# A change to a kernel

A Trainium2 kernel in raw Bass. Each change is traced through the code before it is run; then its result is given, and at the end why.

## The inputs

The reference program's inputs, by name, type and shape:

~~~text
L0_attn_z: float32 [4, 1024, 128]
L0_attn_ln_scale: float32 [128]
L0_attn_ln_bias: float32 [128]
L0_attn_w_qkv: float32 [128, 384]
L0_attn_w_proj: float32 [128, 128]
L0_attn_b_proj: float32 [128]
L0_ffn_W_r: float32 [128, 128]
L0_ffn_W_k: float32 [128, 128]
L0_ffn_W_v: float32 [128, 128]
L0_ffn_mu_r: float32 [128]
L0_ffn_mu_k: float32 [128]
L1_attn_W_attn: float32 [128, 384]
L1_attn_W_proj: float32 [128, 128]
L1_ffn_Wg: float32 [8, 128]
L1_ffn_W1: float32 [8, 128, 512]
L1_ffn_b1: float32 [8, 512]
L1_ffn_W2: float32 [8, 512, 128]
L1_ffn_b2: float32 [8, 128]
~~~

## The kernel

This version passes the check below. Parts that the changes do not touch are left out, as marked.

~~~python
import concourse.bass as bass
from concourse import mybir
from contextlib import ExitStack
F32 = mybir.dt.float32
BF16 = mybir.dt.bfloat16
I32 = mybir.dt.int32
ALU = mybir.AluOpType
ACT = mybir.ActivationFunctionType
AX = mybir.AxisListType
P = 128
B, T, D, H, HD = 4, 1024, 128, 16, 8
NT = B * T // P
TB = T // P
EPS = 1e-5
ATT_SCALE = float(HD) ** -0.5
NPART = 3
ROWS = NPART * NPART * HD
KROWS = 96
HQ = 4
QUADS = B * H // HQ
LM = 64
PAIRS = H // 2
NPAIR = B * PAIRS
E, TOPK = 8, 2
CAP = int(round(TOPK * B * T * 1.05 / E))
# ... lines 26 to 28 left out
BANK = 512
class Link:
    def __init__(self, eng, sem, turn=None, per=0, start=0):
        self.eng, self.sem, self.turn, self.per, self.n = eng, sem, turn, per, start
    def __call__(self, ins):
        self.n += 1
        ins.then_inc(self.sem, 1)
        self.eng.wait_ge(self.sem, self.n if self.turn is None else self.turn * self.per + self.n)
    def end(self):
        assert self.n == self.per, self.n
def at(turn, per, k):
    return turn * per + k
def over_last(ap, n):
    return ap.unsqueeze(2).broadcast_to([ap.shape[0], ap.shape[1], n])
class Program:
    pass
def make(nc, ctx, ins):
# ... lines 46 to 49 left out
    g.sb = lambda name, shape, dt=F32: ctx.enter_context(nc.sbuf_tensor(name, shape, dt))
    sems = {}
    def sem(name):
        if name not in sems:
            sems[name] = ctx.enter_context(nc.semaphore(name))
        return sems[name]
    g.sem = sem
    g.dram = lambda name, shape, dt=F32: nc.dram_tensor(name, shape, dt, kind="Internal").ap()
    g.ps = ctx.enter_context(nc.psum_tensor("psum", [P, 8 * BANK], F32))
    g.bank = lambda k, n=1: g.ps[:, k * BANK:(k + n) * BANK]
    g.X = g.sb("x_res", [P, NT, D])
    g.XN = g.sb("x_norm", [P, NT, D])
    g.G = g.sb("gate_or_attn", [P, NT, D])
    g.ident = g.sb("ident", [P, P])
    g.wqkv0 = g.sb("wqkv0", [P, 3, P])
    g.wproj0 = g.sb("wproj0", [P, P])
    g.wrT = g.sb("wrT", [P, P])
    g.wkT = g.sb("wkT", [P, P])
    g.wvT = g.sb("wvT", [P, P])
    g.wqkv1 = g.sb("wqkv1", [P, 3 * P])
    g.wproj1 = g.sb("wproj1", [P, P])
    g.wgT = g.sb("wgT", [P, E])
    g.b1T = g.sb("b1T", [P, E * HC])
# ... lines 73 to 76 left out
    g.headmask = g.sb("headmask", [P, H])
    g.q_ops = g.dram("q_ops", [QUADS, HQ, ROWS + NPART, T], BF16)
    g.k_ops = g.dram("k_ops", [QUADS, HQ, ROWS, T], BF16)
    g.v_ops = g.dram("v_ops", [QUADS, P, HQ, TB * 2 * HD])
    g.av_out = g.dram("av_out", [QUADS, HQ, 2 * HD, T])
    g.x_disp = g.dram("x_disp", [E * CAP + ENTRIES, D])
    g.y_exp = g.dram("y_exp", [E * CAP, D])
    g.recs = g.dram("recs", [B, H, T])
    g.q1_keep = g.dram("q1_keep", [B, P, T])
    return g
def setup(g, ctx):
    nc, sem = g.nc, g.sem
    with ExitStack() as mem:
        raw = mem.enter_context(nc.sbuf_tensor("w_raw", [P, 3 * D], F32))
# ... lines 91 to 97 stand in the diff
            xin = g.x_in.rearrange("b (n p) d -> p (b n) d", p=P)
            for b in range(B):
                sp.dma_start(g.X[:, b * TB:(b + 1) * TB, :], xin[:, b * TB:(b + 1) * TB, :])\
                  .then_inc(sem("setup_moved"), 16)
            for i, w in enumerate((g.W_r, g.W_k, g.W_v)):
                sp.dma_start(wrkv[:, i, :], w[:, :]).then_inc(sem("w_loaded"), 16)
            sp.dma_start(wg[:, :], g.Wg[:, :]).then_inc(sem("w_loaded"), 16)
            sp.dma_start(b1raw[:, :], g.b1.rearrange("e (c p) -> (e c) p", p=P)).then_inc(sem("w_loaded"), 16)
            sp.dma_start(raw[:, :], g.w_qkv[:, :]).then_inc(sem("w_loaded"), 16)
            sp.dma_start(g.wproj0[:, :], g.w_proj[:, :]).then_inc(sem("setup_moved"), 16)
            sp.dma_start(g.wqkv1[:, :], g.W_attn[:, :]).then_inc(sem("setup_moved"), 16)
            sp.dma_start(g.wproj1[:, :], g.W_proj[:, :]).then_inc(sem("setup_moved"), 16)
            sp.dma_start(g.bproj[:, :], g.b_proj.rearrange("(a n) -> a n", a=1).broadcast_to([P, D]))\
              .then_inc(sem("setup_moved"), 16)
            for i, v in enumerate((g.ln_scale, g.ln_bias, g.mu_r, g.mu_k)):
# ... lines 113 to 127 stand in the diff
            link(nc.gpsimd.memset(g.ident[:, :], 0.0))
            nc.gpsimd.affine_select(out=g.ident[:, :], in_=g.ident[:, :], compare_op=ALU.not_equal, fill=1.0,
                                    base=0, pattern=[[-1, P]], channel_multiplier=1).then_inc(sem("ident_set"), 1)
            link(nc.gpsimd.memset(g.headmask[:, :], float(LM) / T))
            link(nc.gpsimd.affine_select(out=g.headmask[:, :], in_=g.headmask[:, :], compare_op=ALU.is_ge,
                                         fill=0.0, base=0, pattern=[[-HD, H]], channel_multiplier=1))
            link(nc.gpsimd.affine_select(out=g.headmask[:, :], in_=g.headmask[:, :], compare_op=ALU.is_ge,
                                         fill=0.0, base=HD - 1, pattern=[[HD, H]], channel_multiplier=-1))
            nc.gpsimd.memset(zeros[:, :], 0.0).then_inc(sem("zeros_set"), 1)
# ... lines 137 to 140 left out
        def _(dve):
            dve.wait_ge(sem("zeros_set"), 1)
            link = Link(dve, sem("dve_step"))
            link(nc.vector.reduce_sum(g.mask4[:, :], g.headmask[:, :].rearrange("p (j i) -> p i j", i=4), AX.X))
            nc.vector.tensor_scalar(g.mask4[:, :], g.mask4[:, :], float(T) / LM, None, ALU.mult)
            dve.wait_ge(sem("w_loaded"), 16 * 10)
            for c in range(3):
                nc.vector.tensor_copy(g.wqkv0[:, c, :], raw[:, :].rearrange("p (n c) -> p n c", c=3)[:, :, c])
            nc.vector.tensor_scalar(g.cols[:, 4:6], g.cols[:, 2:4], -1.0, 1.0, ALU.mult, ALU.add)
            dve.wait_ge(sem("wT_ready"), 1)
            for i, dst in enumerate((g.wrT, g.wkT, g.wvT)):
                nc.vector.tensor_copy(dst[:, :], g.ps[:, i * P:(i + 1) * P])
            nc.vector.tensor_copy(g.wgT[:, :], g.ps[:, 3 * P:3 * P + E])
            nc.vector.tensor_copy(g.b1T[:, :], g.bank(1)[:, 0:E * HC])
            g.dve_steps = link.n
        @block.tensor
        def _(pe):
            pe.wait_ge(sem("ident_set"), 1)
            pe.wait_ge(sem("w_loaded"), 16 * 10)
            for i in range(3):
                nc.tensor.transpose(g.ps[:, i * P:(i + 1) * P], wrkv[:, i, :], g.ident[:, :])
# ... lines 162 to 167 stand in the diff
        sb = lambda name, shape, dt=F32: mem.enter_context(nc.sbuf_tensor(name, shape, dt))
        sm = sb("a_small", [P, 8, TB])
        xc = sb("a_xc", [P, TB, D])
        sq = sb("a_sq", [P, TB, D])
        xnb = sb("a_xnb", [P, TB, D])
        znb = sb("a_znb", [P, TB, D])
        xnT = sb("a_xnT", [P, T + 1])
        znT = sb("a_znT", [P, T])
        xrT = sb("a_xrT", [P, T])
        xkT = sb("a_xkT", [P, T])
        tmp = sb("a_tmp", [P, T])
        tmp2 = sb("a_tmp2", [P, T])
        res = [sb(f"a_res{c}", [P, T]) for c in "qk"]
        part = [[sb(f"a_{c}{i}", [P, T], BF16) for i in range(NPART)] for c in "qk"]
        vs = sb("a_vs", [P, H, TB, 2 * HD])
        rg = sb("a_rg", [P, T])
        ka = sb("a_ka", [P, T])
        kaT = sb("a_kaT", [P, T])
        pr = sb("a_pr", [P, T])
        sg = sb("a_sg", [P, T])
# ... lines 188 to 223 stand in the diff
                    nc.vector.scalar_tensor_tensor(dst[:, :], xnT[:, 1:T + 1], g.cols[:, 2 + j:3 + j], tmp[:, :],
                                                   ALU.mult, ALU.add).then_inc(sem("a_shifted"), 1)
                    dve.wait_ge(sem("a_shifted"), at(b, 2, j + 1))
                for j, src in enumerate((D2, D3)):
# ... lines 228 to 250 stand in the diff
                pool.wait_ge(sem("a_var"), at(b, 2, 2))
                nc.gpsimd.tensor_tensor(r28, v28, g.eps_pow[:, :], ALU.pow).then_inc(sem("a_rstd"), 1)
                pool.wait_ge(sem("a_xn"), at(b, 1, 1))
# ... lines 254 to 336 stand in the diff
MAXES = 64
ITEMS = MAXES + 1
LATE = 4
LEAD = 8
MAX_BANKS = 3
E_RING = 6
def layer0_attention(g):
    nc, sem = g.nc, g.sem
    with ExitStack() as mem:
        sb = lambda name, shape, dt=F32: mem.enter_context(nc.sbuf_tensor(name, shape, dt))
        q = [sb(f"b_q{c}", [KROWS, HQ, T], BF16) for c in range(SLOTS)]
        k = [sb(f"b_k{c}", [KROWS, HQ, T], BF16) for c in range(SLOTS)]
        v = [sb(f"b_v{c}", [P, HQ * P + 2 * HD]) for c in range(SLOTS)]
        ex = sb("b_exp_ring", [P, E_RING, 2, BANK])
        acc = sb("b_acc", [P, 2, BANK])
        mx = sb("b_mx", [P, MAXES])
        m = sb("b_m", [P, HQ * TB])
# ... lines 354 to 359 stand in the diff
    last_quad = lambda j, c: isinstance(j, int) and j * SLOTS + c == QUADS - 1
    beyond = lambda j, c: isinstance(j, int) and j * SLOTS + c >= QUADS
    through = lambda u: ITEMS + (u + 1 + LEAD) * ITEMS // UNITS
    def items(j, c, lo, hi):
        for n in range(lo, hi):
            cc, i = c + n // ITEMS, n % ITEMS
            if beyond(j, cc):
                if not beyond(j, cc - 1) and i == 0:
                    yield ITEMS * cc, cc - 1, None
            elif i == LATE:
# ... lines 370 to 373 left out
    with nc.Block() as block:
        @block.vector
        def _(dve):
            for c in range(SLOTS):
                nc.vector.memset(q[c][64:KROWS, :, :], 0.0)
                nc.vector.memset(k[c][64:KROWS, :, :], 1.0)
                nc.vector.memset(v[c][:, HQ * P:], 0.0).then_inc(sem("b_rows_set"), 1)
            nc.vector.memset(credit[:, 4:5], 0.0).then_inc(sem("b_exp_done"), 2)
            def item(j, n, c, block):
# ... lines 383 to 385 left out
                if block is not None:
                    if (n % ITEMS, block) == (LATE + 1, LATE) and isinstance(j, int) and j * SLOTS + c == 0:
                        nc.vector.memset(credit[:, 5:6], 0.0).then_inc(sem("b_max_done"), 1)
                    nc.vector.reduce_max(mx[:, block:block + 1], bank, AX.X)\
                      .then_inc(sem("b_max_done"), 1)
                    if block == MAXES - 1:
                        dve.wait_ge(sem("b_max_done"), count)
                        nc.vector.reduce_max(m[:, :],
                                             mx[:, :].rearrange("p (n a) -> p n a", a=2), AX.X)\
# ... lines 395 to 397 left out
                mT = bank[0:HQ * TB, 0:P]
                if not (isinstance(j, int) and j * SLOTS + c == 0):
                    dve.wait_ge(sem("b_m_loaded"), val(j, 16 * NPART, c, 0))
                link = Link(dve, sem("b_dve"), j, 3 * SLOTS, 3 * c)
                link(nc.vector.tensor_scalar(neg[:, 0, :], mT, -1.0, None, ALU.mult))
                link(nc.vector.scalar_tensor_tensor(neg_rest[:, :], mT, -1.0, neg[:, 0, :], ALU.mult, ALU.subtract))
                link(nc.vector.tensor_copy(neg[:, 1, :], neg_rest[:, :]))
                nc.vector.tensor_tensor(neg[:, 2, :], neg_rest[:, :], neg[:, 1, :], ALU.subtract)\
# ... lines 406 to 416 left out
        def _(act):
            def evacuate(j, half):
                act.wait_ge(sem("b_av"), val(j, GROUPS, 0, TB * (half + 1) + 3))
                s = half % 2
                act.wait_ge(sem(f"b_stored{s}"), val(j, 16 * HQ, 0, 16 * HQ * (half // 2 + 1)))
# ... lines 422 to 442 left out
        def _(pe):
            def item(j, n, c, block):
# ... lines 445 to 456 left out
                nc.tensor.matmul(g.bank(n % MAX_BANKS), q[s][:, h, t * P:(t + 1) * P],
                                 k[s][:, h, half * BANK:(half + 1) * BANK], start=True, stop=True)\
                  .then_inc(sem("b_max_scores"), counts)
            def times_v(j, c, group):
# ... lines 461 to 465 left out
                for h in range(HQ):
                    e = ex[:, (n + h // 2) % E_RING, h % 2, :]
                    last = nc.tensor.matmul(g.ps[32 * h:32 * h + 32, 3 * BANK:4 * BANK],
                                            v[s][:, h * P + kb * 2 * HD:h * P + kb * 2 * HD + 32], e,
                                            start=(kb == 0), stop=(kb == TB - 1))
                last.then_inc(sem("b_av"), 1)
            def quad(j, c, carry, flush):
                s = c % SLOTS
                for u in range(UNITS):
                    n = UNITS * c + u
                    half, kb, pair = u // 16, u // 2 % TB, u % 2
                    if u == 0:
                        pe.wait_ge(sem("b_m_loaded"), val(j, 16 * NPART, c, 16 * NPART))
                    todo = list(items(j, c, through(u - 1), through(u)))
                    pe.wait_ge(sem("b_exp_done"), val(j, UNITS, 0, n + 1))
                    for i in range(2):
                        h = 2 * pair + i
                        last = nc.tensor.matmul(g.bank(4 + 2 * (u % 2) + i), k[s][:, h, kb * P:(kb + 1) * P],
                                                q[s][:, h, half * BANK:(half + 1) * BANK], start=True, stop=True)
# ... lines 485 to 494 left out
                    times_v(j, c, GROUPS - 1)
            pe.wait_ge(sem("b_rows_set"), SLOTS)
            for it in items(0, 0, 0, through(-1)):
                item(0, *it)
            with pe.Fori(0, LOOPED) as j:
                for c in range(SLOTS):
                    quad(j, c, c > 0, c == SLOTS - 1)
            for c in range(SLOTS + 1):
# ... lines 503 to 508 stand in the diff
                nc.gpsimd.memset(credit[:, 2 + s:3 + s], 0.0).then_inc(sem(f"b_stored{s}"), 16 * HQ)
        @block.sync
        def _(sp):
            def load(quad, c):
                one = bass.ds(quad, 1)
                sp.dma_start(q[c][0:ROWS + NPART, :, :], g.q_ops[one, :, :, :].rearrange("a h r t -> (a r) h t"))\
                  .then_inc(sem(f"b_loaded{c}"), 16)
                sp.dma_start(k[c][0:ROWS, :, :], g.k_ops[one, :, :, :].rearrange("a h r t -> (a r) h t"))\
                  .then_inc(sem(f"b_loaded{c}"), 16)
                sp.dma_start(v[c][:, 0:HQ * P], g.v_ops[one, :, :, :].rearrange("a p h n -> (a p) (h n)"))\
                  .then_inc(sem(f"b_loaded{c}"), 16)
            def store_maxima(j, c):
                n = ITEMS * (c + 1) + (1 if last_quad(j, c) else LATE + 1)
                sp.wait_ge(sem("b_max_done"), j * (SLOTS * ITEMS) + n)
                for i in range(NPART):
                    dst = q[c % SLOTS][ROWS + i:ROWS + i + 1, :, :].rearrange("r h (t x) -> r (h t) x", x=P)
                    sp.dma_start(dst, neg[:, i, :]).then_inc(sem("b_m_loaded"), 16)
            def store_half(j, c, half):
                sp.wait_ge(sem("b_acc"), val(j, 2, c, half + 1 + 1))
                for h in range(HQ):
                    dst = g.av_out[bass.ds(j * SLOTS + c, 1), h, :, half * BANK:(half + 1) * BANK]
                    sp.dma_start(dst.rearrange("a r t -> (a r) t"), acc[32 * h:32 * h + 2 * HD, half, :])\
                      .then_inc(sem(f"b_stored{half}"), 16)
            def quad(j, c):
                store_half(j, c, 0)
                if not last_quad(j, c):
                    store_maxima(j, c + 1)
                store_half(j, c, 1)
                if not beyond(j, c + SLOTS):
                    sp.wait_ge(sem("b_av"), val(j, GROUPS, c, GROUPS + 3))
                    load(j * SLOTS + (c + SLOTS), c)
            sp.wait_ge(sem("b_rows_set"), SLOTS)
# ... lines 541 to 546 stand in the diff
            for c in range(SLOTS + 1):
# ... lines 548 to 572 stand in the diff
    nc, sem = g.nc, g.sem
    g.LG = g.sb("logits", [P, NT, E])
    g.KS = g.sb("k_softmax", [P, NPAIR, LM])
    g.KB = g.sb("k_blocks", [P, NPAIR, P])
    g.NV = g.sb("nv", [P, NPAIR + WIDE, HD])
    g.KL = g.sb("kl_sums", [P, B, LM])
    g.CW = g.sb("choice_weight", [P, TOPK, NT])
    g.gates = g.sb("r_gates", [P, NT, E])
    g.gx = g.sb("r_gx", [P, NT, E])
    g.oh = g.sb("r_onehot", [P, TOPK, NT, E])
    g.rsum = g.sb("r_sum", [P, NT])
    g.fold = g.sb("r_fold", [P, TOPK * NT, 6])
# ... lines 585 to 587 left out
    g.iint = g.sb("r_iota_int", [P, E + TOPK * NT], I32)
    g.iof = g.sb("r_iota", [P, E + TOPK * NT])
    with ExitStack() as mem:
        sb = lambda name, shape, dt=F32: mem.enter_context(nc.sbuf_tensor(name, shape, dt))
# ... lines 592 to 598 left out
        xc = sb("c_xc", [P, TB, D])
        xnb = sb("c_xnb", [P, TB, D])
# ... lines 601 to 606 left out
        qlm = sb("c_qlm", [P, H, LM])
# ... lines 608 to 610 left out
        enT = sb("c_enT", [P, TB, H * LM])
# ... lines 612 to 616 left out
    D0, D1, D2, D3 = (g.bank(2 * i, 2) for i in range(4))
    s8, mu8, ss8, v8, rstd8, kmx, ksum, krec = (sm[:, i, :] for i in range(8))
    tiles = lambda ap: ap.rearrange("p (n c) -> p n c", c=P)
    KPS = g.ps[:, 0:PAIRS * LM].rearrange("p (n c) -> p n c", c=LM)
    LGPS = g.bank(1)[:, 0:TB * E]
    NVPS = g.ps[:, 0:4 * LM].rearrange("p (i n) -> p i n", i=4)
    NORM_LINKS = 6
    with nc.Block() as block:
        @block.vector
        def _(dve):
            def router(part):
                link = Link(dve, sem("dve_step"), start=g.dve_steps)
# ... lines 629 to 658 left out
            def norm(n, part):
                mine = bass.ds(n * TB, TB)
                link = Link(dve, sem("c_norm"), n, NORM_LINKS, (0, 0, 1, 4, 5, 6)[part])
                if part == 0:
                    dve.wait_ge(sem("c_s"), at(n, 1, 1))
                    nc.vector.tensor_tensor(t1[:, :, :], tiles(D0), g.XN[:, mine, :], ALU.add).then_inc(sem("c_t1"), 1)
                    dve.wait_ge(sem("c_t1"), at(n, 1, 1))
                if part == 1:
                    link(nc.vector.tensor_tensor(t1[:, :, :], t1[:, :, :], g.G[:, mine, :], ALU.mult))
                    if not isinstance(n, int):
                        dve.wait_ge(sem("c_x_kept"), n)
                    nc.vector.tensor_tensor(xb[:, :, :], g.X[:, mine, :], t1[:, :, :], ALU.add).then_inc(sem("c_x"), 1)
                    dve.wait_ge(sem("c_x"), at(n, 1, 1))
                if part == 2:
                    link(nc.vector.reduce_sum(s8, xb[:, :, :], AX.X))
                    link(nc.vector.tensor_scalar(mu8, s8, 1.0 / D, None, ALU.mult))
                    link(nc.vector.tensor_tensor(xc[:, :, :], xb[:, :, :], over_last(mu8, D), ALU.subtract))
                if part == 3:
                    link(nc.vector.tensor_tensor(t1[:, :, :], xc[:, :, :], xc[:, :, :], ALU.mult))
                if part == 4:
                    link(nc.vector.reduce_sum(ss8, t1[:, :, :], AX.X))
                    nc.vector.tensor_scalar(v8, ss8, 1.0 / D, EPS, ALU.mult, ALU.add).then_inc(sem("c_var"), 1)
                if part == 5:
                    dve.wait_ge(sem("c_rstd"), at(n, 1, 1))
                    if not isinstance(n, int):
                        dve.wait_ge(sem("c_xT_ps"), n)
                        dve.wait_ge(sem("c_xn_kept"), n)
                    nc.vector.tensor_tensor(xnb[:, :, :], xc[:, :, :], over_last(rstd8, D), ALU.mult)\
                      .then_inc(sem("c_xn"), 1)
            def batch(b, more):
                link = Link(dve, sem("c_dve"), b, 6)
# ... lines 690 to 701 left out
                nc.vector.tensor_tensor(kx[:, :, :], KPS, over_last(kmx, LM), ALU.subtract).then_inc(sem("c_kx"), 1)
                for p in range(PAIRS):
                    dve.wait_ge(sem("c_n_ps"), at(b, PAIRS, p + 1))
                    nc.vector.reduce_max(nm[:, p:p + 1], (D1, D2)[p % 2], AX.X, negate=True).then_inc(sem("c_nm"), 1)
                    if p == 0:
# ... lines 707 to 709 left out
                        nc.vector.tensor_tensor(g.KS[:, bass.ds(b * PAIRS, PAIRS), :], ke[:, :, :],
                                                over_last(krec, LM), ALU.mult).then_inc(sem("c_K"), 1)
                        dve.wait_ge(sem("c_zeroed"), 2)
                        for i in range(2):
                            half = slice(LM * i, LM * i + LM)
                            nc.vector.tensor_tensor(g.KB[half, bass.ds(b * PAIRS, PAIRS), half], ke[half, :, :],
                                                    over_last(krec[half, :], LM), ALU.mult).then_inc(sem("c_K"), 1)
# ... lines 717 to 726 left out
                for r in range(2):
                    for i in range(2):
                        half = slice(LM * i, LM * i + LM)
                        src = g.bank(1)[half, r * P:(r + 1) * P].rearrange("p (j c) -> p j c", j=4)
                        c = (2 * r + i) * HD
                        dst = g.NV[half, bass.ds(b * PAIRS, PAIRS), :].rearrange("p (j r) d -> p j r d", r=2)
# ... lines 733 to 748 left out
        def _(pool):
            nc.gpsimd.memset(credit[:, 0:1], 0.0).then_inc(sem("c_q_kept"), 16)
            nc.gpsimd.memset(credit[:, 1:2], 0.0).then_inc(sem("c_nv_kept"), 4)
            def rstd(n):
                pool.wait_ge(sem("c_var"), at(n, 1, 1))
                nc.gpsimd.tensor_tensor(rstd8, v8, g.eps_pow[:, :], ALU.pow).then_inc(sem("c_rstd"), 1)
            rstd(0)
            nc.gpsimd.memset(g.KB[:, :, :], 0.0).then_inc(sem("c_zeroed"), 1)
            nc.gpsimd.memset(g.NV[:, NPAIR:, :], 0.0).then_inc(sem("c_zeroed"), 1)
            link = Link(pool, sem("pool_step"), start=g.pool_steps)
# ... lines 759 to 769 left out
        def _(act):
            def keep_x(n):
                act.wait_ge(sem("c_x"), at(n, 1, 1))
                act.activation(g.X[:, bass.ds(n * TB, TB), :], xb[:, :, :], ACT.Copy).then_inc(sem("c_x_kept"), 1)
            def keep_xn(n):
                act.wait_ge(sem("c_xn"), at(n, 1, 1))
                act.activation(g.XN[:, bass.ds(n * TB, TB), :], xnb[:, :, :], ACT.Copy).then_inc(sem("c_xn_kept"), 1)
            def batch(b, more):
                act.wait_ge(sem("c_xT_ps"), at(b, 1, 1))
                act.activation(xT[:, :], D0, ACT.Copy).then_inc(sem("c_xT"), 1)
                act.wait_ge(sem("c_q_ps"), at(b, 1, 1))
                act.wait_ge(sem("c_q_kept"), at(b, 16, 16))
                act.activation(qT[:, :], D1, ACT.Copy).then_inc(sem("c_qT"), 1)
                act.wait_ge(sem("c_k_ps"), at(b, 1, 1))
                act.activation(kT[:, :], D2, ACT.Copy).then_inc(sem("c_kT"), 1)
                act.wait_ge(sem("c_v_ps"), at(b, 1, 1))
                act.activation(v1[:, :, :], tiles(D3), ACT.Copy).then_inc(sem("c_v"), 1)
                act.wait_ge(sem("c_lg"), at(b, 1, 1))
                act.activation(g.LG[:, bass.ds(b * TB, TB), :], LGPS.rearrange("p (n e) -> p n e", e=E), ACT.Copy)\
                   .then_inc(sem("c_lg_kept"), 1)
                act.wait_ge(sem("c_kx"), at(b, 1, 1))
                act.activation(ke[:, :, :], kx[:, :, :], ACT.Exp).then_inc(sem("c_ke"), 1)
                def transposed_out(p):
                    act.wait_ge(sem("c_enT_ps"), at(b, PAIRS, p + 1))
                    act.activation(enT[:, :, p * P:(p + 1) * P], tiles(D3), ACT.Copy).then_inc(sem("c_enT"), 1)
                for p in range(PAIRS):
                    act.wait_ge(sem("c_nm"), at(b, PAIRS, p + 1))
                    if p >= 2:
                        act.wait_ge(sem("c_enT_ps"), at(b, PAIRS, p - 1))
                    act.activation(en[:, p % 2, :], (D1, D2)[p % 2], ACT.Exp, bias=nm[:, p:p + 1],
                                   accum_out=nden[:, p:p + 1]).then_inc(sem("c_en"), 1)
                    if p >= 1:
                        transposed_out(p - 1)
                    if p == 4 and more:
                        keep_x(b + 1)
                    if p == 2 and not more:
                        act.wait_ge(sem("r_gx"), 1)
                        act.activation(g.gates[:, :, :], g.gx[:, :, :], ACT.Exp).then_inc(sem("r_exp"), 1)
                transposed_out(PAIRS - 1)
                if more:
                    keep_xn(b + 1)
# ... lines 811 to 816 left out
        def _(pe):
            def project(n):
                pe.wait_ge(sem("c_oT"), at(n, 1, 1))
                rows_times(nc, D0, oT, g.wproj0[:, :]).then_inc(sem("c_s"), 1)
            def batch(b, more):
# ... lines 822 to 827 left out
                wide(nc, D1, g.wqkv1[:, 0:P], xT[:, :]).then_inc(sem("c_q_ps"), 1)
                wide(nc, D2, g.wqkv1[:, P:2 * P], xT[:, :]).then_inc(sem("c_k_ps"), 1)
                rows_times(nc, D3, xT, g.wqkv1[:, 2 * P:3 * P]).then_inc(sem("c_v_ps"), 1)
                rows_times(nc, g.bank(1), xT, g.wgT[:, :]).then_inc(sem("c_lg"), 1)
# ... lines 832 to 880 left out
        def _(sp):
            def load(b):
# ... lines 883 to 885 left out
                src = g.recs[bass.ds(b, 1), :, :].rearrange("a h t -> (a h) t").unsqueeze(1).broadcast_to([H, HD, T])
                sp.dma_start(den[:, :], src).then_inc(sem("c_av"), 16)
# ... lines 888 to 892 left out
            for i, (lo, hi) in enumerate(parts):
                for b in range(lo, hi):
                    src = g.av_out[b * 4:b * 4 + 4, :, HD, :].rearrange("q h (c t) -> (q h) c t", t=P)
                    sp.dma_start(dens[:, b, :], src).then_inc(sem(f"c_dens{i}"), 16)
# ... lines 897 to 913 left out
def inverse_and_routing(g):
    nc, sem = g.nc, g.sem
# ... lines 916 to 919 left out
    with ExitStack() as mem:
        sb = lambda name, shape, dt=F32: mem.enter_context(nc.sbuf_tensor(name, shape, dt))
        A = sb("i_a", [P, NPAIR, P])
        X = sb("i_x", [P, NPAIR, P])
# ... lines 924 to 937 left out
    with nc.Block() as block:
        @block.gpsimd
        def _(pool):
            link = Link(pool, sem("pool_step"), start=g.pool_steps)
            nc.gpsimd.memset(z[:, NPAIR:, :], 0.0).then_inc(sem("i_wm"), 1)
# ... lines 943 to 954 left out
            flat = lambda ap: ap.rearrange("p k n -> p (k n)")
# ... lines 956 to 974 left out
        def _(dve):
# ... lines 976 to 979 left out
            for half in halves:
                nc.vector.tensor_copy(eye2[half, :], g.ident[half, half]).then_inc(sem("i_eyes"), 1)
            for i, f in enumerate((7.0, 15.0, 13.0)):
                nc.vector.tensor_scalar(eyes[:, i, :], g.ident[:, :], f, None, ALU.mult).then_inc(sem("i_eyes"), 1)
            dve.wait_ge(sem("i_eyes"), 5)
            link = Link(dve, sem("dve_step"), start=g.dve_steps)
# ... lines 986 to 989 left out
            nc.vector.tensor_tensor(AQ[:, :, LM:P], eye2[:, :].unsqueeze(1).broadcast_to([P, NPAIR, LM]),
                                    over_last(den[:, :], LM), ALU.mult).then_inc(sem("i_den"), 1)
# ... lines 992 to 999 left out
            with dve.Fori(0, ITERS) as it:
                for stage in range(2):
                    for n in range(NG):
                        dve.wait_ge(sem("i_mm"), at(it, MM0, stage * NG + n + 1))
# ... lines 1004 to 1012 left out
        def _(act):
# ... lines 1014 to 1026 left out
            with act.Fori(0, ITERS) as it:
                for n in range(NG):
                    act.wait_ge(sem("i_mm"), at(it, MM0, 2 * NG + n + 1))
# ... lines 1030 to 1033 left out
            act.wait_ge(sem("i_act"), AC * (ITERS + 1))
# ... lines 1035 to 1039 left out
            act.activation(z[:, 0:NPAIR, :], firsts, ACT.Copy).then_inc(sem("i_z_out"), 1)
# ... lines 1041 to 1044 left out
            for r in range(2):
                for i, half in enumerate(halves):
                    c = 16 * r + HD * i
                    act.activation(wm[half, :, r, c:c + HD], w[half, :, r, :], ACT.Copy).then_inc(sem("i_wm"), 1)
        @block.tensor
        def _(pe):
# ... lines 1051 to 1071 left out
            pe.wait_ge(sem("i_act"), NG)
# ... lines 1073 to 1076 left out
            with pe.Fori(0, ITERS) as it:
                for n in range(NG):
                    pe.wait_ge(sem("i_act"), at(it, AC, 2 * n + 2))
                    pe.wait_ge(sem("i_dve"), at(it, DV, 2 * NG + n + 1))
# ... lines 1081 to 1085 left out
                for n in range(NG):
                    pe.wait_ge(sem("i_dve"), at(it, DV, DV + NG + n + 1))
# ... lines 1088 to 1100 left out
def layer1_attention(g):
    nc, sem = g.nc, g.sem
    QS = 4
    with ExitStack() as mem:
        sb = lambda name, shape, dt=F32: mem.enter_context(nc.sbuf_tensor(name, shape, dt))
# ... lines 1106 to 1126 left out
    with nc.Block() as block:
# ... lines 1128 to 1136 left out
        def _(dve):
            nc.vector.memset(sums[:, :, :], 0.0).then_inc(sem("f_sums"), 1)
            dve.wait_ge(sem("f_sums"), 1)
            for r in range(2):
                for i in range(2):
                    c = 16 * r + HD * i
                    nc.vector.memset(sums[LM * i:LM * i + LM, r, c:c + HD], 1.0).then_inc(sem("f_sums"), 1)
# ... lines 1144 to 1146 left out
            def step(b, t, own, before):
                if own:
# ... lines 1149 to 1151 left out
                    nc.vector.reduce_max(mh[:, s, :], ps, AX.X).then_inc(sem("f_max"), 1)
# ... lines 1153 to 1245 left out
XT = -(-CAP // P)
LASTROWS = CAP - (XT - 1) * P
CHUNKS = [(i * CAP // 3, (i + 1) * CAP // 3) for i in range(3)]
def experts(g):
    nc, sem = g.nc, g.sem
    with ExitStack() as mem:
        sb = lambda name, shape, dt=F32: mem.enter_context(nc.sbuf_tensor(name, shape, dt))
# ... lines 1253 to 1264 left out
    rows = lambda t: P if t < XT - 1 else LASTROWS
    with nc.Block() as block:
        @block.sync
        def _(sp):
            def load(j, c):
                one = bass.ds(j * 2 + c, 1)
                flat = lambda ap: ap.rearrange("a p n -> (a p) n")
# ... lines 1272 to 1278 left out
                sp.dma_start(w1[c][:, :], flat(g.W1[one, :, :])).then_inc(sem(s), 16)
# ... lines 1280 to 1282 left out
            def store(j, c):
                sp.wait_ge(sem("e_y"), ex(j, 3, c, 3))
                first = (j * 2 + c) * CAP
                sp.dma_start(g.y_exp[bass.ds(first, (XT - 1) * P), :].rearrange("(t p) d -> p t d", p=P),
                             y[c][:, 0:XT - 1, :]).then_inc(sem(f"e_stored{c}"), 16)
                sp.dma_start(g.y_exp[bass.ds(first + (XT - 1) * P, LASTROWS), :], y[c][0:LASTROWS, XT - 1, :])\
                  .then_inc(sem(f"e_stored{c}"), 16)
# ... lines 1290 to 1295 left out
            for c in range(2):
                store(E // 2 - 1, c)
                sp.wait_ge(sem(f"e_stored{c}"), 32 * (E // 2 + 1))
# ... lines 1299 to 1303 left out
        def _(dve):
            with dve.Fori(0, E // 2) as j:
                for c in range(2):
                    nc.vector.tensor_copy(b1[c][:, :], g.b1T[:, bass.ds((j * 2 + c) * HC, HC)]).then_inc(sem("e_b1"), 1)
# ... lines 1308 to 1366 left out
def combine(g):
    nc, sem = g.nc, g.sem
    with ExitStack() as mem:
        sb = lambda name, shape, dt=F32: mem.enter_context(nc.sbuf_tensor(name, shape, dt))
# ... lines 1371 to 1373 left out
    with nc.Block() as block:
# ... lines 1375 to 1383 left out
        def _(dve):
            link = Link(dve, sem("dve_step"), start=g.dve_steps)
            def finish(b):
# ... lines 1387 to 1390 left out
                nc.vector.tensor_tensor(g.X[:, s, :], g.X[:, s, :], f[:, s, :], ALU.add).then_inc(sem("g_x"), 1)
            for b in range(B):
# ... lines 1393 to 1396 left out
                nc.vector.tensor_tensor(f[:, s, :], yk[:, 0, s, :], yk[:, 1, s, :], ALU.add).then_inc(sem("g_f"), 1)
# ... lines 1398 to 1408 left out
        def _(sp):
            dst = g.out.rearrange("b (n p) d -> p (b n) d", p=P)
            for b in range(B):
                s = slice(b * TB, (b + 1) * TB)
                sp.wait_ge(sem("g_x"), b + 1)
                sp.dma_start(dst[:, s, :], g.X[:, s, :]).then_inc(sem("out_stored"), 16)
# ... lines 1415 to 1441 left out
    for i, (shape, dtype) in enumerate(_OUTS):
# ... lines 1443 to 1448 left out
~~~

## The check

Each version is built for the chip and then run in the instruction-level simulator with its race detector on. The run must end, and the outputs must be finite and agree with the reference within bounds. A version can fail by a data race, a semaphore race, a deadlock, NaN or inf, wrong values, a read of memory that it has not written, or a refusal by the build. The simulator fills memory that was never written with NaN and refuses most reads of bytes that still belong to an earlier tile.

## Change 1, to the kernel above

~~~diff
--- before.py
+++ after.py
@@ -91,7 +91,7 @@
         wrkv = mem.enter_context(nc.sbuf_tensor("wrkv_raw", [P, 3, D], F32))
         wg = mem.enter_context(nc.sbuf_tensor("wg_raw", [E, D], F32))
         b1raw = mem.enter_context(nc.sbuf_tensor("b1_raw", [E * HC, P], F32))
-        zeros = mem.enter_context(nc.sbuf_tensor("zeros", [P, 2048], F32))
+        zeros = mem.enter_context(nc.sbuf_tensor("zeros", [P, NPART * T // 2], F32))
     with nc.Block() as block:
         @block.sync
         def _(sp):
@@ -113,15 +113,10 @@
                 sp.dma_start(g.cols[:, i:i + 1], v.rearrange("(p a) -> p a", a=1))\
                   .then_inc(sem("w_loaded"), 16)
             sp.wait_ge(sem("zeros_set"), 1)
-            rows = E * CAP
-            flat = g.x_disp[0:rows, :].rearrange("(q r) d -> q (r d)", q=E * 5)
-            for i in range(0, CAP * D // 5, 2048):
-                n = min(2048, CAP * D // 5 - i)
-                sp.dma_start(flat[:, i:i + n], zeros[0:E * 5, 0:n]).then_inc(sem("setup_moved"), 16)
             sp.dma_start(g.q_ops.rearrange("q h r t -> (q h) r t")[:, ROWS:ROWS + NPART, :],
                          zeros[0:QUADS * HQ, 0:NPART * T // 2].bitcast(BF16).rearrange("p (r t) -> p r t", r=NPART))\
               .then_inc(sem("setup_moved"), 16)
-            sp.wait_ge(sem("setup_moved"), 16 * (B + 4 + 1 + -(-(CAP * D // 5) // 2048)))
+            sp.wait_ge(sem("setup_moved"), 16 * (B + 4 + 1))
         @block.gpsimd
         def _(pool):
             link = Link(pool, sem("pool_step"))
@@ -162,6 +157,25 @@
             nc.tensor.transpose(g.ps[:, 3 * P:3 * P + E], wg[:, :], g.ident[0:E, 0:E])
             nc.tensor.transpose(g.bank(1)[:, 0:E * HC], b1raw[:, :], g.ident[0:E * HC, 0:E * HC])\
               .then_inc(sem("wT_ready"), 1)
+def rows_times(nc, dst, lhs, rhs):
+    n = rhs.shape[1]
+    for t in range(TB):
+        last = nc.tensor.matmul(dst[:, t * n:(t + 1) * n], lhs[:, t * P:(t + 1) * P], rhs, start=True, stop=True)
+    return last
+def wide(nc, dst, lhs, rhs):
+    for j in range(T // BANK):
+        last = nc.tensor.matmul(dst[:, j * BANK:(j + 1) * BANK], lhs, rhs[:, j * BANK:(j + 1) * BANK],
+                                start=True, stop=True)
+    return last
+def fold(link, nc, tmp, dst, src, op):
+    n = src.shape[1]
+    link(nc.gpsimd.tensor_tensor(tmp[:, 0:n, 0:4], src[:, :, 0:4], src[:, :, 4:8], op))
+    link(nc.gpsimd.tensor_tensor(tmp[:, 0:n, 4:6], tmp[:, 0:n, 0:2], tmp[:, 0:n, 2:4], op))
+    link(nc.gpsimd.tensor_tensor(dst.unsqueeze(2), tmp[:, 0:n, 4:5], tmp[:, 0:n, 5:6], op))
+ITERS = 6
+GR = 4
+NG = NPAIR // GR
+WIDE = P // HD
 def layer0_inputs(g):
     nc, sem = g.nc, g.sem
     with ExitStack() as mem:
@@ -188,36 +202,43 @@
     D0, D1, D2, D3 = (g.bank(2 * i, 2) for i in range(4))
     tiles = lambda ap: ap.rearrange("p (n c) -> p n c", c=P)
     s8, mu8, ss8, v8, rstd8, t8, v28, r28 = (sm[:, i, :] for i in range(8))
-    STORES = 2 * NPART * NPART + 1
-    def turn_over(eng, b):
-        eng.wait_ge(sem("a_stored"), at(b, 16 * STORES, 16 * STORES))
-        eng.wait_ge(sem("a_gate"), at(b, 1, 1))
-        eng.wait_ge(sem("a_xn_kept"), at(b, 1, 1))
+    NORM_LINKS = 7
+    def all_batches(eng, batch):
+        batch(0, False, True)
+        with eng.Fori(1, B - 1) as b:
+            batch(b, True, True)
+        batch(B - 1, True, False)
     with nc.Block() as block:
         @block.vector
         def _(dve):
-            nc.vector.memset(xnT[:, 0:1], 0.0)
-            nc.vector.memset(vs[:, :, :, HD:2 * HD], 1.0).then_inc(sem("a_const"), 1)
-            dve.wait_ge(sem("a_const"), 1)
-            with dve.Fori(0, B) as b:
-                link = Link(dve, sem("a_dve"), b, 9)
-                x = g.X[:, bass.ds(b * TB, TB), :]
-                link(nc.vector.reduce_sum(s8, x, AX.X))
-                link(nc.vector.tensor_scalar(mu8, s8, 1.0 / D, None, ALU.mult))
-                link(nc.vector.tensor_tensor(xc[:, :, :], x, over_last(mu8, D), ALU.subtract))
-                link(nc.vector.tensor_tensor(sq[:, :, :], xc[:, :, :], xc[:, :, :], ALU.mult))
-                link(nc.vector.reduce_sum(ss8, sq[:, :, :], AX.X))
-                nc.vector.tensor_scalar(v8, ss8, 1.0 / D, EPS, ALU.mult, ALU.add).then_inc(sem("a_var"), 1)
-                dve.wait_ge(sem("a_rstd"), at(b, 2, 1))
-                nc.vector.tensor_tensor(xnb[:, :, :], xc[:, :, :], over_last(rstd8, D), ALU.mult)\
-                  .then_inc(sem("a_xn"), 1)
-                link(nc.vector.tensor_tensor(t8, rstd8, rstd8, ALU.mult))
-                link(nc.vector.tensor_tensor(t8, t8, ss8, ALU.mult))
-                nc.vector.tensor_scalar(v28, t8, 1.0 / D, EPS, ALU.mult, ALU.add).then_inc(sem("a_var"), 1)
-                dve.wait_ge(sem("a_rstd"), at(b, 2, 2))
-                dve.wait_ge(sem("a_xn"), at(b, 1, 1))
-                nc.vector.tensor_tensor(znb[:, :, :], xnb[:, :, :], over_last(r28, D), ALU.mult)\
-                  .then_inc(sem("a_zn"), 1)
+            def norm(n, part, before=True):
+                link = Link(dve, sem("a_norm"), n, NORM_LINKS, (0, 3, 5, 7)[part])
+                x = g.X[:, bass.ds(n * TB, TB), :]
+                if part == 0:
+                    link(nc.vector.reduce_sum(s8, x, AX.X))
+                    link(nc.vector.tensor_scalar(mu8, s8, 1.0 / D, None, ALU.mult))
+                    link(nc.vector.tensor_tensor(xc[:, :, :], x, over_last(mu8, D), ALU.subtract))
+                elif part == 1:
+                    link(nc.vector.tensor_tensor(sq[:, :, :], xc[:, :, :], xc[:, :, :], ALU.mult))
+                    link(nc.vector.reduce_sum(ss8, sq[:, :, :], AX.X))
+                    nc.vector.tensor_scalar(v8, ss8, 1.0 / D, EPS, ALU.mult, ALU.add).then_inc(sem("a_var"), 1)
+                elif part == 2:
+                    if before:
+                        dve.wait_ge(sem("a_T_ps"), n * 2)
+                        dve.wait_ge(sem("a_xn_kept"), n)
+                    dve.wait_ge(sem("a_rstd"), at(n, 2, 1))
+                    nc.vector.tensor_tensor(xnb[:, :, :], xc[:, :, :], over_last(rstd8, D), ALU.mult)\
+                      .then_inc(sem("a_xn"), 1)
+                    link(nc.vector.tensor_tensor(t8, rstd8, rstd8, ALU.mult))
+                    link(nc.vector.tensor_tensor(t8, t8, ss8, ALU.mult))
+                    nc.vector.tensor_scalar(v28, t8, 1.0 / D, EPS, ALU.mult, ALU.add).then_inc(sem("a_var"), 1)
+                else:
+                    dve.wait_ge(sem("a_rstd"), at(n, 2, 2))
+                    dve.wait_ge(sem("a_xn"), at(n, 1, 1))
+                    nc.vector.tensor_tensor(znb[:, :, :], xnb[:, :, :], over_last(r28, D), ALU.mult)\
+                      .then_inc(sem("a_zn"), 1)
+            def batch(b, before, more):
+                link = Link(dve, sem("a_dve"), b, 2)
                 dve.wait_ge(sem("a_xnT"), at(b, 1, 1))
                 for j, dst in enumerate((xrT, xkT)):
                     link(nc.vector.tensor_scalar(tmp[:, :], xnT[:, 0:T], g.cols[:, 4 + j:5 + j], None, ALU.mult))
@@ -228,23 +249,40 @@
                     dve.wait_ge(sem("a_part1"), at(b, 2, j + 1))
                     nc.vector.tensor_tensor(res[j][:, :], src, part[j][0][:, :], ALU.subtract)\
                       .then_inc(sem("a_res"), 1)
+                if more:
+                    norm(b + 1, 0)
                 for j in range(2):
                     dve.wait_ge(sem("a_part2"), at(b, 2, j + 1))
+                    if before and j == 0:
+                        dve.wait_ge(sem("a_stored2"), b * (16 * 2 * NPART))
                     nc.vector.tensor_tensor(part[j][2][:, :], res[j][:, :], part[j][1][:, :], ALU.subtract)\
                       .then_inc(sem("a_part3"), 1)
+                if more:
+                    norm(b + 1, 1)
                 dve.wait_ge(sem("a_relu"), at(b, 1, 1))
                 nc.vector.tensor_tensor(kaT[:, :], ka[:, :], ka[:, :], ALU.mult).then_inc(sem("a_kact"), 1)
+                if more:
+                    norm(b + 1, 2)
                 dve.wait_ge(sem("a_sigr"), at(b, 1, 1))
                 dve.wait_ge(sem("a_kv"), at(b, 1, 1))
+                if before:
+                    dve.wait_ge(sem("a_gate"), b)
                 nc.vector.tensor_tensor(pr[:, :], rg[:, :], D3, ALU.mult).then_inc(sem("a_prod"), 1)
+                if more:
+                    norm(b + 1, 3)
                 dve.wait_ge(sem("a_prod"), at(b, 1, 1))
                 dve.wait_ge(sem("a_sigp"), at(b, 1, 1))
                 nc.vector.tensor_tensor(g.G[:, bass.ds(b * TB, TB), :], tiles(pr[:, :]), tiles(sg[:, :]), ALU.mult)\
                   .then_inc(sem("a_gate"), 1)
                 link.end()
-                turn_over(dve, b)
+            for part_ in range(4):
+                norm(0, part_, before=False)
+            nc.vector.memset(xnT[:, 0:1], 0.0).then_inc(sem("a_const"), 1)
+            dve.wait_ge(sem("a_const"), 2)
+            all_batches(dve, batch)
         @block.gpsimd
         def _(pool):
+            nc.gpsimd.memset(vs[:, :, :, HD:2 * HD], 1.0).then_inc(sem("a_const"), 1)
             with pool.Fori(0, B) as b:
                 pool.wait_ge(sem("a_var"), at(b, 2, 1))
                 nc.gpsimd.tensor_tensor(rstd8, v8, g.eps_pow[:, :], ALU.pow).then_inc(sem("a_rstd"), 1)
@@ -254,83 +292,85 @@
                 nc.gpsimd.tensor_tensor(g.XN[:, bass.ds(b * TB, TB), :], xnb[:, :, :],
                                         g.bproj[:, :].unsqueeze(1).broadcast_to([P, TB, D]), ALU.add)\
                   .then_inc(sem("a_xn_kept"), 1)
-                turn_over(pool, b)
         @block.scalar
         def _(act):
-            with act.Fori(0, B) as b:
+            def batch(b, before, more):
                 act.wait_ge(sem("a_T_ps"), at(b, 2, 1))
                 act.activation(xnT[:, 1:T + 1], D0, ACT.Copy).then_inc(sem("a_xnT"), 1)
                 act.wait_ge(sem("a_T_ps"), at(b, 2, 2))
                 act.activation(znT[:, :], D1, ACT.Identity, bias=g.cols[:, 1:2], scale=g.cols[:, 0:1])\
                    .then_inc(sem("a_znT"), 1)
                 for j, src in enumerate((D2, D3)):
+                    if before and j == 0:
+                        act.wait_ge(sem("a_stored0"), b * (16 * 2 * NPART))
                     act.wait_ge(sem("a_qk"), at(b, 2, j + 1))
                     act.activation(part[j][0][:, :], src, ACT.Copy).then_inc(sem("a_part1"), 1)
+                if before:
+                    act.wait_ge(sem("a_stored1"), b * (16 * 2 * NPART))
                 for j in range(2):
                     act.wait_ge(sem("a_res"), at(b, 2, j + 1))
                     act.activation(part[j][1][:, :], res[j][:, :], ACT.Copy).then_inc(sem("a_part2"), 1)
+                act.wait_ge(sem("a_kk"), at(b, 1, 1))
+                act.activation(ka[:, :], D2, ACT.Relu).then_inc(sem("a_relu"), 1)
                 act.wait_ge(sem("a_v"), at(b, 1, 1))
+                if before:
+                    act.wait_ge(sem("a_v_stored"), b * 16)
                 act.activation(vs[:, :, :, 0:HD].rearrange("p h n d -> p n h d"),
                                D0.rearrange("p (n h d) -> p n h d", h=H, d=HD), ACT.Copy).then_inc(sem("a_vs"), 1)
-                act.wait_ge(sem("a_kk"), at(b, 1, 1))
-                act.activation(ka[:, :], D2, ACT.Relu).then_inc(sem("a_relu"), 1)
                 act.wait_ge(sem("a_r"), at(b, 1, 1))
                 act.activation(rg[:, :], D1, ACT.Sigmoid).then_inc(sem("a_sigr"), 1)
                 act.wait_ge(sem("a_prod"), at(b, 1, 1))
                 act.activation(sg[:, :], pr[:, :], ACT.Sigmoid).then_inc(sem("a_sigp"), 1)
-                turn_over(act, b)
+            all_batches(act, batch)
         @block.tensor
         def _(pe):
-            def rows_times(dst, lhs, rhs):
-                for t in range(TB):
-                    last = nc.tensor.matmul(dst[:, t * P:(t + 1) * P], lhs[:, t * P:(t + 1) * P], rhs,
-                                            start=True, stop=True)
-                return last
-            def wide(dst, lhs, rhs):
-                for j in range(T // BANK):
-                    last = nc.tensor.matmul(dst[:, j * BANK:(j + 1) * BANK], lhs, rhs[:, j * BANK:(j + 1) * BANK],
-                                            start=True, stop=True)
-                return last
-            with pe.Fori(0, B) as b:
-                pe.wait_ge(sem("a_xn"), at(b, 1, 1))
-                for t in range(TB):
-                    last = nc.tensor.transpose(D0[:, t * P:(t + 1) * P], xnb[:, t, :], g.ident[:, :])
-                last.then_inc(sem("a_T_ps"), 1)
-                pe.wait_ge(sem("a_zn"), at(b, 1, 1))
-                for t in range(TB):
-                    last = nc.tensor.transpose(D1[:, t * P:(t + 1) * P], znb[:, t, :], g.ident[:, :])
-                last.then_inc(sem("a_T_ps"), 1)
+            def transposes(n, before=True):
+                for dst, src, ready, out in ((D0, xnb, "a_xn", "a_vs"), (D1, znb, "a_zn", "a_sigr")):
+                    pe.wait_ge(sem(ready), at(n, 1, 1))
+                    if before:
+                        pe.wait_ge(sem(out), n)
+                    for t in range(TB):
+                        last = nc.tensor.transpose(dst[:, t * P:(t + 1) * P], src[:, t, :], g.ident[:, :])
+                    last.then_inc(sem("a_T_ps"), 1)
+            def batch(b, before, more):
                 pe.wait_ge(sem("a_znT"), at(b, 1, 1))
-                wide(D2, g.wqkv0[:, 0, :], znT[:, :]).then_inc(sem("a_qk"), 1)
-                wide(D3, g.wqkv0[:, 1, :], znT[:, :]).then_inc(sem("a_qk"), 1)
+                wide(nc, D2, g.wqkv0[:, 0, :], znT[:, :]).then_inc(sem("a_qk"), 1)
+                if before:
+                    pe.wait_ge(sem("a_prod"), b)
+                wide(nc, D3, g.wqkv0[:, 1, :], znT[:, :]).then_inc(sem("a_qk"), 1)
                 pe.wait_ge(sem("a_xnT"), at(b, 1, 1))
-                rows_times(D0, znT, g.wqkv0[:, 2, :]).then_inc(sem("a_v"), 1)
-                pe.wait_ge(sem("a_shifted"), at(b, 2, 1))
-                rows_times(D1, xrT, g.wrT[:, :]).then_inc(sem("a_r"), 1)
+                rows_times(nc, D0, znT, g.wqkv0[:, 2, :]).then_inc(sem("a_v"), 1)
                 pe.wait_ge(sem("a_shifted"), at(b, 2, 2))
                 pe.wait_ge(sem("a_res"), at(b, 2, 1))
-                wide(D2, g.wkT[:, :], xkT[:, :]).then_inc(sem("a_kk"), 1)
+                wide(nc, D2, g.wkT[:, :], xkT[:, :]).then_inc(sem("a_kk"), 1)
+                rows_times(nc, D1, xrT, g.wrT[:, :]).then_inc(sem("a_r"), 1)
                 pe.wait_ge(sem("a_kact"), at(b, 1, 1))
                 pe.wait_ge(sem("a_res"), at(b, 2, 2))
-                rows_times(D3, kaT, g.wvT[:, :]).then_inc(sem("a_kv"), 1)
-                turn_over(pe, b)
+                rows_times(nc, D3, kaT, g.wvT[:, :]).then_inc(sem("a_kv"), 1)
+                if more:
+                    transposes(b + 1)
+            transposes(0, before=False)
+            all_batches(pe, batch)
         @block.sync
         def _(sp):
-            with sp.Fori(0, B) as b:
-                def store(ops, j, i, rows):
-                    for r in rows:
-                        dst = ops[bass.ds(b * (H // HQ), H // HQ), :, r * HD:(r + 1) * HD, :]
-                        sp.dma_start(dst.rearrange("q h d t -> (q h) d t"), part[j][i][:, :])\
-                          .then_inc(sem("a_stored"), 16)
-                for i, name in ((0, "a_part1"), (1, "a_part2"), (2, "a_part3")):
-                    sp.wait_ge(sem(name), at(b, 2, 2))
-                    store(g.q_ops, 0, i, [NPART * i + j for j in range(NPART)])
-                    store(g.k_ops, 1, i, [NPART * j + i for j in range(NPART)])
+            def batch(b, before, more):
+                for i in range(NPART):
+                    sp.wait_ge(sem(f"a_part{i + 1}"), at(b, 2, 2))
+                    for j, ops in enumerate((g.q_ops, g.k_ops)):
+                        for m in range(NPART):
+                            r = NPART * i + m if j == 0 else NPART * m + i
+                            dst = ops[bass.ds(b * (H // HQ), H // HQ), :, r * HD:(r + 1) * HD, :]
+                            sp.dma_start(dst.rearrange("q h d t -> (q h) d t"), part[j][i][:, :])\
+                              .then_inc(sem(f"a_stored{i}"), 16)
                 sp.wait_ge(sem("a_vs"), at(b, 1, 1))
+                sp.wait_ge(sem("a_const"), 2)
                 sp.dma_start(g.v_ops[bass.ds(b * (H // HQ), H // HQ), :, :, :].rearrange("q p h n -> p q h n"),
                              vs[:, :, :, :].rearrange("p (q h) n c -> p q h (n c)", q=H // HQ))\
-                  .then_inc(sem("a_stored"), 16)
-            sp.wait_ge(sem("a_stored"), 16 * STORES * B)
+                  .then_inc(sem("a_v_stored"), 16)
+            all_batches(sp, batch)
+            for i in range(NPART):
+                sp.wait_ge(sem(f"a_stored{i}"), 16 * 2 * NPART * B)
+            sp.wait_ge(sem("a_v_stored"), 16 * B)
 SLOTS = 3
 UNITS = 32
 GROUPS = UNITS // 2
@@ -354,6 +394,7 @@
         credit = sb("b_credit", [P, 6])
         neg_rest = sb("b_neg_rest", [HQ * TB, P])
         neg = sb("b_neg", [HQ * TB, NPART, P], BF16)
+        zeros = sb("b_zeros", [E * 5, 2048])
     AV = g.bank(3)
     LOOPED = QUADS // SLOTS - 1
     val = lambda j, per, c, n: j * (SLOTS * per) + (c * per + n)
@@ -503,6 +544,7 @@
                 quad(LOOPED, c, c > 0, c == SLOTS)
         @block.gpsimd
         def _(pool):
+            nc.gpsimd.memset(zeros[:, :], 0.0).then_inc(sem("b_zeros"), 1)
             nc.gpsimd.memset(credit[:, 0:1], 0.0).then_inc(sem("b_av"), 3)
             nc.gpsimd.memset(credit[:, 1:2], 0.0).then_inc(sem("b_acc"), 1)
             for s in range(2):
@@ -541,6 +583,11 @@
             for c in range(SLOTS):
                 load(c, c)
             store_maxima(0, 0)
+            sp.wait_ge(sem("b_zeros"), 1)
+            flat = g.x_disp[0:E * CAP, :].rearrange("(q r) d -> q (r d)", q=E * 5)
+            for i in range(0, CAP * D // 5, 2048):
+                n = min(2048, CAP * D // 5 - i)
+                sp.dma_start(flat[:, i:i + n], zeros[:, 0:n]).then_inc(sem("disp_zeroed"), 16)
             with sp.Fori(0, LOOPED) as j:
                 for c in range(SLOTS):
                     quad(j, c)
@@ -548,25 +595,7 @@
                 quad(LOOPED, c)
             for s in range(2):
                 sp.wait_ge(sem(f"b_stored{s}"), 16 * HQ * (QUADS + 1))
-def rows_times(nc, dst, lhs, rhs):
-    n = rhs.shape[1]
-    for t in range(TB):
-        last = nc.tensor.matmul(dst[:, t * n:(t + 1) * n], lhs[:, t * P:(t + 1) * P], rhs, start=True, stop=True)
-    return last
-def wide(nc, dst, lhs, rhs):
-    for j in range(T // BANK):
-        last = nc.tensor.matmul(dst[:, j * BANK:(j + 1) * BANK], lhs, rhs[:, j * BANK:(j + 1) * BANK],
-                                start=True, stop=True)
-    return last
-def fold(link, nc, tmp, dst, src, op):
-    n = src.shape[1]
-    link(nc.gpsimd.tensor_tensor(tmp[:, 0:n, 0:4], src[:, :, 0:4], src[:, :, 4:8], op))
-    link(nc.gpsimd.tensor_tensor(tmp[:, 0:n, 4:6], tmp[:, 0:n, 0:2], tmp[:, 0:n, 2:4], op))
-    link(nc.gpsimd.tensor_tensor(dst.unsqueeze(2), tmp[:, 0:n, 4:5], tmp[:, 0:n, 5:6], op))
-ITERS = 6
-GR = 4
-NG = NPAIR // GR
-WIDE = P // HD
+            sp.wait_ge(sem("disp_zeroed"), 16 * -(-(CAP * D // 5) // 2048))
 def heads_of(ap, mask, n):
     return ap.unsqueeze(1).broadcast_to([P, H, n]), over_last(mask, n)
 def layer0_outputs(g):
~~~

### Trace

1. Hunks in order.
   - Setup `zeros` shrinks from 2048 to `NPART * T // 2` = 1536 columns. The `x_disp` clear and its share of the `setup_moved` wait leave.
   - `rows_times`, `wide`, `fold`, `ITERS`, `GR`, `NG` and `WIDE` move up.
   - `turn_over` and `a_stored` go. `all_batches` peels batches 0 and 3 around `Fori(1, B - 1)`.
   - DVE: `norm(n, part)` on new `a_norm` is interleaved into `batch`. `a_dve` drops from 9 to 2 per turn.
   - Pool takes the `vs` ones memset. ACT puts relu before `vs`. PE puts kk before r, and `transposes(b + 1)` at the end.
   - SP uses `a_stored0..2` and `a_v_stored`.
   - Attention gains `b_zeros` [40, 2048], semaphores `b_zeros` and `disp_zeroed`, and 14 DMAs.

2. Setup counts. The q_ops store reads `zeros[0:64, 0:1536]`, and bitcast that is 3072 bf16 = 3 x 1024, so it fits exactly. Increments on `setup_moved`: 4 for X, then wproj0, wqkv1, wproj1 and bproj, plus one q_ops store: 9. The wait is 16 * (4 + 4 + 1) = 144, which is equal.

3. Link counts. `norm` links 3, 2, 2, 0 times in its parts, starting at (0, 3, 5, 7), so 7 per turn. `batch` links once per j, so 2, and `link.end()` holds. The old 9 = 7 + 2. For n = 2, part 1 waits 14 + 4, then 14 + 5: correct.

4. Small norm buffers. Can `v8` of n+1 be overwritten while Pool reads n? Part 2 of n waits `a_rstd` at 2n+1 first. `v28`: part 3 waits 2n+2. `rstd8`: Pool writes it after `a_var` 2n+3. Its DVE readers are `xnb` (waited by `a_xn` in part 3) and `t8` (linked). `r28` is read by the `znb` product. Before issuing `a_var` 2n+4, DVE waited `a_T_ps` 2(n+1), which needs `a_zn` n+1. All closed by explicit waits.

5. `xnb` and `znb`. norm(b+1, 2) waits `a_T_ps` >= 2(b+1) and `a_xn_kept` >= b+1. For b=0 that is 2 and 1: transposes(0) made both, and Pool's XN write of batch 0 made the other. The third reader, `znb`'s product, precedes the second transposes. `xc` is rewritten in part 0 of the next n, after the `a_xn` wait in the previous part 3.

6. Can ACT overwrite `xnT` or `znT` early? Batch b+1 writes `xnT` after `a_T_ps` 2b+3. PE gives that after `a_xn` b+2, which DVE issues after both `a_shifted` waits. `znT` waits 2b+4. PE issues those transposes behind all matmuls of b, and the Trainium skill's tensor engine page says matmuls start and complete in program order. `xrT` and `xkT` are rewritten after `a_xnT` b+2, behind the same transposes.

7. PSUM, each pair of banks.
   - D0: v waits `a_xnT`. transposes(b+1) waits `a_vs` >= b+1.
   - D1: r comes after `a_znT` (ACT has read D1). The next transposes wait `a_sigr` >= b+1.
   - D2: kk waits `a_res` 2b+1, after `a_part1` 2b+1, so both readers are done. The next qk follows `a_kact` b+1, which needed the relu.
   - D3: kv waits `a_res` 2b+2. The next qk waits `a_prod` >= b+1 when it runs as turn b+1.
   - While DVE reads D2 for res[0], ACT reads D3 for part1[1]: different banks. No two engines meet in one bank.

8. Does moving r behind kk lose a wait? `a_shifted` 2b+2 is waited before both, so `xrT` is covered.

9. Part buffers and their stores. Per i and batch: 2 x 3 DMAs x 16 = 96. ACT waits `a_stored0` >= 96b before part[0][0]; both j are covered. `a_stored1` is waited before the part2 loop, and `a_stored2` before part3. Could a later DMA fill the count? Batch b's stores wait `a_part1/2/3` at 2b+2, which follow the wait, so only b*6 DMAs can have counted. `a_v_stored` >= 16b is likewise before `a_vs` b+1. Final waits are 384 each and 64: equal to four batches.

10. part[j][1] is also read by DVE part3, which `a_stored1` does not cover. ACT's rewrite in b+1 waits `a_res` of b+1 and earlier `a_prod` b+1, both DVE increments behind part3(b). The skill's PSUM page calls ScalarE and VectorE queues strict FIFO and has engine-attached increments fire at completion, so part3 has finished. The same ordering covers `res[j]`: ACT's part2 read was waited by DVE through `a_part2`.

11. Gate buffers. `rg`: ACT waited `a_prod` b+1 at the end of batch b. `ka`: behind the same wait. `kaT`: DVE waited `a_kv`. `pr`: `a_sigp` and `a_gate` >= b. `sg`: ACT's next write waits `a_prod` b+2, issued after DVE's `a_gate` >= b+1.

12. Constants. `a_const` gets 1 from DVE and 1 from Pool. Both waits ask for 2, the total, so the order of arrival does not matter. Pool writes columns HD:2*HD of `vs` and ACT writes 0:HD: disjoint. SP waits 2 before the v store. `xnT[:, 0:1]` is written before any shift.

13. Cycle question. Batch 0: DVE norm(0) needs only Pool. PE transposes(0) has no `out` wait. PE qk needs `a_znT`; ACT parts; DVE shifts and res; kk, relu, kaT. norm(1, 2) waits `a_T_ps` 2, already there. kv, r, sigr, pr. norm(1, 3) gives `a_zn` 2, and transposes(1) needs `a_vs` 1, `a_sigr` 1. Middle b=2: PE's `a_prod` >= 2 comes from turn 1, whose kv is behind it; SP's part3(1) store precedes `a_stored2` 192. Last b=3 has no norm or transposes; counts end at 8 for `a_T_ps` and 28 for `a_norm`. No cycle is found.

14. `x_disp` clear. 8600 rows / 40 = 215 rows = 27520 elements; 13 full chunks and one of 896: 14 DMAs, and the wait is 16 * 14. Pool's memset is its first instruction, so SP's `b_zeros` wait ends. Nobody rewrites `b_zeros` in the block. No printed line of attention touches `x_disp`, and SP's final wait precedes the block's end. Equal names for a semaphore and a tensor already occur with `b_acc`.

15. Space. Attention's printed buffers come to about 86 KB per partition. Another 8 KB and about 57 KB of residents leave it far below 208 KiB; the omitted names would need over 50 KB. Six more semaphores net; the full total cannot be formed from printed lines.

16. The moved `rows_times` and `wide` take `nc` first and every new call passes it. `rows_times` uses n=128 here, so D0 columns are unchanged. Operands are legal: Pool touches only SBUF.

17. Weighing. No fault is met. The riskiest access is ACT's rewrite of part[j][1], closed by `a_stored1` together with the `a_res` wait; next is `xnb`, closed by `a_T_ps` n * 2 and `a_xn_kept` n. The forecast is a pass, with residual doubt on omitted lines and the semaphore total.

Verdict before the run: it passes the check (chance of passing: 88 in 100).

### Result

The version passed the check.

## Why change 1 passed

A near version failed with a data race:

~~~text
RaceCondition: Single-core race (core 0)
READ(a_xnT) without proper synchronization with prior op WRITE(a_xnT) which is DVE instruction #23, but this READ is only synchronized with DVE instructions through #21.
Prior Instruction I-154 : DVE Memset out=[dt.float32@a_xnT_set:[[1025, 128], [1, 1]]] mode=Const constant=0  update:S[a_const]++1
[cut]
~~~

From that version to this one:

~~~diff
--- before.py
+++ after.py
@@ -279,5 +279,5 @@
                 norm(0, part_, before=False)
             nc.vector.memset(xnT[:, 0:1], 0.0).then_inc(sem("a_const"), 1)
-            dve.wait_ge(sem("a_const"), 1)
+            dve.wait_ge(sem("a_const"), 2)
             all_batches(dve, batch)
         @block.gpsimd
~~~

The easiest place to break is `a_const`, which now has two producers. DVE increments it on `nc.vector.memset(xnT[:, 0:1], 0.0)`, and Pool increments it on the memset of `vs[:, :, :, HD:2 * HD]`. A count of 1 may be Pool's alone. `dve.wait_ge(sem("a_const"), 2)` needs both, so column 0 has been written before the first `tensor_scalar` over `xnT[:, 0:T]`.

The near version waited for 1. Its message names the DVE memset of `a_xnT_set`, DVE instruction #23, as the prior write of a READ synchronized only through #21. The read instruction is cut off; likely it is that `tensor_scalar` in batch 0. The code supplies the count of producers and the message supplies the fault. The Trainium skill's Vector engine page adds that the DRAIN after each DVE op does not make a same-engine read after write safe, so program order on DVE would not replace the count.

The other rewrites hold through, among other waits, `a_T_ps` at `n * 2` and `a_xn_kept` for `xnb`, `a_stored0` to `a_stored2` for the parts, `a_vs`, `a_sigr` and `a_prod` for D0, D1 and D3, and `a_kact` for D2.

On a chip. No chip run of this version is shown, and a pass in the simulator leaves that open.

The trace in hindsight. The forecast was right. Step 12 decided it: two increments of `a_const`, a wait for 2, arrival order irrelevant. The near run shows that a wait for 1 on DVE fails. Step 17 ranks part[j][1] and `xnb` as riskiest and does not name this wait, though step 12 had closed it.
Recounted: 9 moves and 144, 7 + 2 links, 96 per part semaphore and batch, 384 and 64 at the end, 27520 elements in 14 DMAs, six net semaphores.
Steps 14 and 15 rested partly on left-out lines: other attention uses of `x_disp`, the space total and the semaphore total. The pass settles those for the build and the simulator.

To carry over. When an initial memset moves to another engine and keeps incrementing the same semaphore, count all its producers: each wait that guards one of the writes must ask for a value that cannot be reached without that write.
